# A change to a kernel

A Trainium2 kernel in raw Bass. Each change is traced through the code before it is run; then its result is given, and at the end why.

## The inputs

From the reference program:

~~~python
kernel_name = 'mk_gnn_resnorm_d4_gnn_r8_17ee26'
~~~

The reference program's inputs, by name, type and shape:

~~~text
x: float32 [6250, 64]
src: int32 [200000]
dst: int32 [200000]
edge_attr_32: float32 [200000, 32]
edge_attr_4: float32 [200000, 4]
edge_type_33: int32 [200000]
edge_type_64: int32 [200000]
L0_gnn_w1: float32 [32, 32]
L0_gnn_b1: float32 [32]
L0_gnn_w2: float32 [32, 1024]
L0_gnn_b2: float32 [1024]
L1_gnn_weight: float32 [8, 64, 64]
L1_gnn_w_comp: float32 [64, 8]
L1_gnn_loop_weight: float32 [64, 64]
L1_gnn_bias: float32 [64]
L2_gnn_weight: float32 [64, 64]
L2_gnn_bias: float32 [64]
L3_gnn_relation_emb: float32 [32, 64]
~~~

## The kernel

This version passes the check below. Parts that the changes do not touch are left out, as marked.

~~~python
from contextlib import ExitStack
import concourse.bass as bass
from concourse import mybir
ALU = mybir.AluOpType
ACT = mybir.ActivationFunctionType
F32 = mybir.dt.float32
I32 = mybir.dt.int32
U32 = mybir.dt.uint32
BF16 = mybir.dt.bfloat16
AX = mybir.AxisListType.X
P = 128
N, D, E = 6250, 64, 200000
# ... lines 13 to 15 left out
EP = 125
ET = E // EP
GS = 2 * P
BG = 8
BT = 2 * BG
NG = -(-(E + NC * (GS - 1)) // GS)
NB = -(-NG // BG)
NB += NB % 2
NG = NB * BG
NT = NG * 2
SLOTS = NG * GS
MUL, HID, SH, NBAS, NREL1 = 16, 32, 4, 8, 64
NREL3 = 32
HP = 3 * HID
RA = HP + 16
R_SH, R_SRC, R_LANE, R_COEF = HP, HP + 4, HP + 5, HP + 8
RB = 4
# ... lines 33 to 40 left out
CBITS = (NC - 1).bit_length()
PACK = 24 // CBITS
SEED = 2
class Chain:
    def __init__(self, eng, sem):
        self.eng, self.sem, self.n = eng, sem, 0
    def step(self, ins):
        self.n += 1
        ins.then_inc(self.sem, 1)
    def sync(self):
        self.eng.wait_ge(self.sem, self.n)
    def do(self, ins):
        self.step(ins)
        self.sync()
# ... lines 55 to 57 left out
def hold(eng, turn, sem, val):
    eng.wait_ge(sem, val)
    eng.sem_inc(turn, 1)
def alloc(nc, ctx):
    def sb(name, shape, dt=F32):
        return ctx.enter_context(nc.sbuf_tensor(name, shape, dt))
    def ps(name, shape, dt=F32):
        return ctx.enter_context(nc.psum_tensor(name, shape, dt))
    def sem(name):
        return ctx.enter_context(nc.semaphore(name))
    return sb, ps, sem
def rank_phase(nc, g, x, src, dst, rec_a, rec_b):
    with ExitStack() as ctx:
        sb, ps, sem = alloc(nc, ctx)
# ... lines 72 to 76 left out
        ones = g["ones_et"]
# ... lines 78 to 91 left out
        iota_done = sem("iota_done")
        fill_done = sem("fill_done")
        loaded = sem("loaded")
# ... lines 95 to 106 stand in the diff
            imprecise = dict(allow_small_or_imprecise_dtypes=True)
            pool.iota(g["row"][:, :], [[1, P]], base=0, channel_multiplier=0, **imprecise).then_inc(iota_done, 1)
            pool.iota(g["lane"][:, :], [[1, 1]], base=0, channel_multiplier=1, **imprecise).then_inc(iota_done, 1)
            pool.iota(gidx[:, :], [[1, NG]], base=0, channel_multiplier=0, **imprecise).then_inc(iota_done, 1)
            f = fill[:, :].rearrange("p (n r) -> p n r", r=RA)
            pool.memset(f[:, :, 0:R_LANE], 0.0).then_inc(fill_done, 1)
            pool.memset(f[:, :, R_LANE:R_LANE + 1], -1.0).then_inc(fill_done, 1)
            pool.memset(f[:, :, R_LANE + 1:RA], 0.0).then_inc(fill_done, 1)
# ... lines 115 to 118 left out
        def _(sp):
            for k, a in enumerate((dst, src)):
                sp.dma_start(raw[k][:, :], a).then_inc(loaded, 16)
            sp.wait_ge(x_zeroed, 1)
            full = (NC - 1) * P
            sp.dma_start(g["x"][:, 0:NC - 1, :], x[0:full, :].rearrange("(c p) d -> p c d", p=P)).then_inc(loaded, 16)
            sp.dma_start(g["x"][0:LAST, NC - 1, :], x[full:N, :]).then_inc(loaded, 16)
# ... lines 126 to 130 left out
            with sp.Fori(0, m_a) as m:
                sp.dma_start(ra[:, bass.ds(m, 1), :], fill[:, :]).then_inc(filled, 16)
            with sp.Fori(0, m_b) as m:
                sp.dma_start(rb[:, bass.ds(m, 1), :], fill_b[:, :]).then_inc(filled, 16)
            sp.wait_ge(filled, 16 * (m_a + m_b))
            sp.wait_ge(loaded, 64)
        @block.tensor
        def _(pe):
            pe.wait_ge(counted, 1)
            pe.matmul(p_small[0:NC, 0:1], count[:, :], g["ones"][0:EP, 0:1], start=True, stop=True).then_inc(totals, 1)
            pe.wait_ge(grouped, 1)
            pe.matmul(p_small[0:NC, 1:2], g["tri_in"][0:NC, 0:NC], gcol[:, 0:1], start=True, stop=True).then_inc(placed, 1)
            pe.matmul(p_offs[0:EP, 0:NC], g256[:, 0:EP], g["tri"][0:NC, 0:NC], start=True, stop=False)
            pe.matmul(p_offs[0:EP, 0:NC], g["tri"][0:EP, 0:EP], count[:, :], start=False, stop=True).then_inc(placed, 1)
            pe.wait_ge(compared, 1)
            for h in range(2):
                pe.matmul(p_map[:, h, 0:NG // 2], g["ones"][0:NC, 0:1], cmp[:, h * (NG // 2):(h + 1) * (NG // 2)],
                          start=True, stop=True).then_inc(mapped, 1)
        @block.vector
        def _(dve):
# ... lines 151 to 158 left out
            dve.wait_ge(loaded, 64)
# ... lines 160 to 172 left out
                    ch.do(dve.tensor_scalar(mask[:, :], high[:, :], g["row"][0:EP, bass.ds(c, 1)], 0.0, ALU.is_equal, ALU.add,
                                            accum_out=count[:, bass.ds(c, 1)]))
# ... lines 175 to 180 left out
                ch.do(dve.tensor_scalar(g256[:, :], g["ones"][0:NC, :], gcol[:, 0:1], float(GS), ALU.mult, ALU.mult))
# ... lines 182 to 197 left out
                ch.do(dve.scalar_tensor_tensor(out=g["map"][k][:, :], in0=four[:, :, 1], scalar=float(2 ** CBITS),
                                               in1=four[:, :, 0], op0=ALU.mult, op1=ALU.add))
                ch.restart()
                with dve.Fori(0, NC) as c:
                    ch.do(dve.tensor_scalar(mask[:, :], high[:, :], g["row"][0:EP, bass.ds(c, 1)], None, ALU.is_equal))
# ... lines 203 to 206 left out
def stage_phase(nc, g, type33, stage_b):
    with ExitStack() as ctx:
        sb, _, sem = alloc(nc, ctx)
# ... lines 210 to 212 left out
        staged = sb("staged_b", [EP, ET, RB])
        loaded, chain_s, packed, stored = (sem("st_" + n) for n in ("loaded", "chain", "packed", "stored"))
        block = ctx.enter_context(nc.Block())
        @block.sync
        def _(sp):
            sp.dma_start(t33[:, :], type33).then_inc(loaded, 16)
            sp.wait_ge(packed, 1)
            sp.dma_start(stage_b[:, :, :], staged[:, :, :]).then_inc(stored, 16)
            sp.wait_ge(stored, 16)
        @block.vector
        def _(dve):
# ... lines 224 to 227 left out
            dve.wait_ge(loaded, 16)
            ch.do(dve.tensor_scalar(rel[:, :], t33[:, :], -1.0, None, ALU.add))
            ch.do(dve.tensor_scalar(neg[:, :], rel[:, :], 0.0, float(NREL3), ALU.is_lt, ALU.mult))
            ch.do(dve.tensor_tensor(staged[:, :, 2], rel[:, :], neg[:, :], ALU.add))
            dve.sem_inc(packed, 1)
def scatter_phase(nc, g, ea_t, ea4, type64, w1, b1, w_comp, rec_a):
    with ExitStack() as ctx:
        sb, ps, sem = alloc(nc, ctx)
        C = 16
        NBLK = ET // C
        W = C * EP
        K_ONE = NREL1 + HID
        K_ALL = K_ONE + 1
        M_ALL = HID + NBAS
        w_all = sb("w_all", [K_ALL, M_ALL])
        zeros = sb("zeros", [P, P], BF16)
        scrap = sb("scrap", [1, 2, HID])
        kinds = [sb(f"kinds{q}", [K_ALL, W]) for q in range(2)]
        t64 = [sb(f"t64_{q}", [NREL1, W], I32) for q in range(2)]
        rec = [sb(f"rec{q}", [EP, C, RA]) for q in range(2)]
        hid = [sb(f"hid{q}", [EP, C, HID]) for q in range(2)]
        rest = sb("hid_rest", [EP, C, HID])
# ... lines 250 to 255 left out
        mask, run, order = sb("s_mask", [EP, ET]), sb("s_run", [EP, ET]), sb("s_order", [EP, ET])
        count, offs = sb("s_count", [EP, NC + 1]), sb("s_offs", [EP, NC + 1])
        gi, gcol = sb("s_gi", [NC, 2], I32), sb("s_gcol", [NC, 2])
# ... lines 259 to 266 stand in the diff
        sh_loaded = [sem(f"sh_loaded{q}") for q in range(2)]
        sent = [sem(f"sent{q}") for q in range(2)]
        ready = sem("s_ready")
        chain_s = sem("s_chain")
        typed = sem("typed")
        hots = sem("hots")
# ... lines 273 to 276 left out
        turn = sem("s_turn")
        block = ctx.enter_context(nc.Block())
        @block.sync
        def _(sp):
            sp.wait_ge(w_zeroed, 1)
            sp.dma_start(w_all[0:NREL1, HID:M_ALL], w_comp).then_inc(loaded, 16)
            sp.dma_start(w_all[NREL1:K_ONE, 0:HID], w1).then_inc(loaded, 16)
            sp.dma_start(w_all[K_ONE:K_ALL, 0:HID], b1).then_inc(loaded, 16)
            with sp.Fori(0, NBLK // 2) as it:
                for q in range(2):
# ... lines 287 to 291 left out
                    sp.dma_start(rec[q][:, :, R_SH:R_SH + SH], ea4[:, bass.ds(b * C, C), :]).then_inc(sh_loaded[q], 16)
        @block.gpsimd
        def _(pool):
            for q in range(2):
                pool.dma_start(scrap[:, q, :], b1).then_inc(sent[q], 16)
            with pool.Fori(0, NBLK // 2) as it:
                for q in range(2):
# ... lines 299 to 302 left out
                    for j in range(C):
                        pool.indirect_dma_start(rec_a[:, :], bass.IndirectOffsetOnAxis(ap=slot[q][:, j:j + 1], axis=0),
                                                rec[q][:, j, :], None).then_inc(sent[q], 16)
# ... lines 306 to 308 left out
        def _(pe):
            pe.wait_ge(ready, 1)
            pe.wait_ge(loaded, 48)
            for k in range(2):
                pe.matmul(p_deg[k][:, 0:NC], zeros[:, :], zeros[:, 0:NC], start=True, stop=False, skip_group_check=True)
            pe.sem_inc(edges_done, SEED)
            pe.sem_inc(deg_done, 1)
            def blocks(it):
                for q in range(2):
# ... lines 318 to 321 left out
                    for j in range(C):
                        ins = pe.matmul(p_all[q][0:EP, j // 8, (j % 8) * M_ALL:(j % 8 + 1) * M_ALL], kinds[q][:, j * EP:(j + 1) * EP],
                                        w_all[:, :], start=True, stop=True)
                    ins.then_inc(edges_done, 1)
                    hold(pe, turn, hots, b + 1)
                    for k in range(2):
                        for j in range(C):
                            ins = pe.matmul(p_deg[k][:, 0:NC], ohl[:, k, j, :], ohh[:, k, j, :], start=False,
                                            stop=False, skip_group_check=True)
                    ins.then_inc(deg_done, 1)
# ... lines 332 to 365 left out
        def _(dve):
# ... lines 367 to 370 left out
            ch.step(dve.tensor_copy(p_row[:, 0:P], g["row"][:, :]))
# ... lines 372 to 377 left out
            lane3 = p_row[0:EP, 0:P].unsqueeze(1).broadcast_to([EP, C, P])
# ... lines 379 to 381 left out
                ch.do(dve.tensor_scalar(mask[:, :], high[:, :], g["row"][0:EP, bass.ds(c, 1)], 0.0, ALU.is_equal, ALU.add,
                                        accum_out=count[:, bass.ds(c, 1)]))
            def order_node(c):
                ch.do(dve.tensor_scalar(mask[:, :], high[:, :], g["row"][0:EP, bass.ds(c, 1)], None, ALU.is_equal))
# ... lines 386 to 395 left out
                ch.do(dve.tensor_scalar(g256[:, :], g["ones"][0:NC, :], gcol[:, 0:1], float(GS), ALU.mult, ALU.mult))
# ... lines 397 to 412 left out
                ch.do(dve.scalar_tensor_tensor(out=g["map"][1][:, :], in0=four[:, :, 1], scalar=float(2 ** CBITS),
                                               in1=four[:, :, 0], op0=ALU.mult, op1=ALU.add))
# ... lines 415 to 456 left out
def shared(g, names):
    for n in names:
        if n not in g["sems"]:
            g["sems"][n] = g["top"].enter_context(g["nc"].semaphore(n))
    return [g["sems"][n] for n in names]
def clear_shared(nc, sems):
# ... lines 463 to 467 left out
def bc(ap, shape):
    return ap.broadcast_to(shape)
# ... lines 470 to 474 left out
def norm_phase(nc, g, upd, scale, table, tag, bias=None, relu=False):
    with ExitStack() as ctx:
        sb, ps, sem = alloc(nc, ctx)
# ... lines 478 to 480 left out
        both = shared(g, ("n_chain", "var_done", "root_done", "x_done"))
# ... lines 482 to 516 left out
def times_phase(nc, g, src, weight, width, dst, tag, w=None):
    with ExitStack() as ctx:
        sb, ps, sem = alloc(nc, ctx)
        K = 7
        stage = sb("stage" + tag, [P, K, D])
        turned = sb("turned" + tag, [D, 8, P])
        w = sb("w" + tag, [D, width]) if w is None else w
        p_turn = ps("p_turn" + tag, [D, 8, P])
        p_out = ps("p_out" + tag, [P, 512])
        loaded = sem("t_loaded" + tag)
        both = shared(g, ("staged", "turn_done", "copied", "out_done", "kept", "t_turn"))
        staged, turn_done, copied, out_done, kept, turn = both
# ... lines 529 to 531 left out
        def _(sp):
            if weight is not None:
                sp.dma_start(w[:, :], weight).then_inc(loaded, 16)
            else:
                sp.sem_inc(loaded, 16)
            sp.wait_ge(loaded, 16)
        @block.vector
        def _(dve):
            dve.sem_inc(kept, 1)
            with dve.Fori(0, NC // K) as i:
                hold(dve, turn, kept, i + 1)
                dve.tensor_copy(stage[:, :, :], src[:, bass.ds(i * K, K), 0:D]).then_inc(staged, 1)
                hold(dve, turn, out_done, i + 1)
                dve.tensor_copy(dst[:, bass.ds(i * K, K), 0:width],
                                p_out[:, 0:K * width].rearrange("p (k d) -> p k d", d=width)).then_inc(kept, 1)
        @block.tensor
        def _(pe):
            pe.wait_ge(loaded, 16)
            with pe.Fori(0, NC // K) as i:
                hold(pe, turn, staged, i + 1)
                for k in range(K):
                    ins = pe.transpose(p_turn[:, k, :], stage[:, k, :], g["ident"][:, :])
                ins.then_inc(turn_done, 1)
                hold(pe, turn, copied, i + 1)
                for k in range(K):
                    ins = pe.matmul(p_out[:, k * width:(k + 1) * width], turned[:, k, :], w[:, :], start=True, stop=True)
                ins.then_inc(out_done, 1)
        @block.scalar
        def _(act):
            with act.Fori(0, NC // K) as i:
                hold(act, turn, turn_done, i + 1)
                act.activation(turned[:, 0:K, :], p_turn[:, 0:K, :], ACT.Copy).then_inc(copied, 1)
# ... lines 564 to 569 left out
def chunks(eng, gmap, word):
    v = eng.value_load(gmap[0:1, bass.ds(word, 1)], min_val=0, max_val=2 ** (CBITS * PACK) - 1)
    regs = [eng.to_reg((v >> (CBITS * f)) & (2 ** CBITS - 1)) for f in range(PACK)]
    return [eng.bass.s_assert_within(eng.snap(r), 0, NC - 1,
                                     skip_runtime_bounds_check_because="the map's entries are made with a minimum with NC - 1")
            for r in regs]
def add_groups(dve, ch, chunk, acc, part):
    for k, c in enumerate(chunk):
        at = acc[:, bass.ds(c, 1), :]
        ch.do(dve.tensor_tensor(at, at, part(k), ALU.add))
def product_phase(nc, g, x, w2, b2, rec_a, stage_b, rec_b, acc):
    with ExitStack() as ctx:
        sb, ps, sem = alloc(nc, ctx)
        COLS = 4 * MUL * MUL
        KH = HID + 1
        SB = ET // BT
        w2s, w_rest = sb("w2s", [KH, COLS]), sb("w_rest", [KH, COLS])
        w_part = [sb(f"w_part{k}", [KH, COLS], BF16) for k in range(3)]
        w_stack = [sb(f"w_stack{k}", [3 * KH, COLS], BF16) for k in range(2)]
        K3 = 3 * HID
        ident_b = sb("l0_ident_b", [P, P], BF16)
        rec = [sb(f"l0_rec{q}", [P, BT, RA]) for q in range(2)]
        idx = [sb(f"l0_idx{q}", [P, BT], U32) for q in range(2)]
        rcb = [sb(f"l0_rcb{q}", [EP, BT, RB]) for q in range(2)]
        hot = [sb(f"l0_hot{q}", [P, BT, P]) for q in range(2)]
        xg = [sb(f"l0_xg{q}", [P, BT, D]) for q in range(2)]
        feat = [sb(f"feat{q}", [P, BT, 6, MUL]) for q in range(2)]
# ... lines 597 to 604 stand in the diff
        loaded, rec_in = sem("l0_loaded"), [sem(f"rec_in{q}") for q in range(2)]
        gathered = [sem(f"l0_gathered{q}") for q in range(2)]
        rcb_in, rcb_sent = [sem(f"rcb_in{q}") for q in range(2)], [sem(f"rcb_sent{q}") for q in range(2)]
# ... lines 608 to 613 stand in the diff
        def _(sp):
            sp.dma_start(w2s[0:HID, :], w2).then_inc(loaded, 16)
            sp.dma_start(w2s[HID:HID + 1, :], b2).then_inc(loaded, 16)
            sp.wait_ge(w_split, 1)
            for k, parts in enumerate(((0, 1, 2), (0, 1, 0))):
                for i, part in enumerate(parts):
                    sp.dma_start(w_stack[k][i * HID:(i + 1) * HID, :], w_part[part][0:HID, :]).then_inc(w_stacked, 16)
                    sp.dma_start(w_stack[k][K3 + i:K3 + i + 1, :], w_part[part][HID:KH, :]).then_inc(w_stacked, 16)
# ... lines 622 to 627 stand in the diff
                sp.dma_start(rcb[q][:, :, :], stage_b[:, q * BT:(q + 1) * BT, :]).then_inc(rcb_in[q], 16)
            with sp.Fori(0, SB // 2 - 1) as it:
                for q in range(2):
# ... lines 631 to 633 left out
            with sp.Fori(SB // 2 - 1, NB // 2) as it:
# ... lines 635 to 637 left out
        def _(pool):
            ch = Chain(pool, pc)
            def one(it, q, scattering):
                b = it * 2 + q
                hold(pool, turn, rec_in[q], it * 16 + 16)
                ch.step(pool.tensor_copy(idx[q][:, :], rec[q][:, :, R_SRC]))
                ch.step(pool.tensor_copy(g["src_a"][:, bass.ds(b * BT, BT)], rec[q][:, :, R_SRC]))
                ch.step(pool.tensor_copy(g["lane_a"][:, bass.ds(b * BT, BT)], rec[q][:, :, R_LANE]))
# ... lines 646 to 650 left out
                f, r = feat[q], rec[q]
                x0 = xg[q][:, :, 0:MUL]
                x1 = xg[q][:, :, MUL:D].rearrange("p t (u i) -> p t u i", i=3)
# ... lines 654 to 666 stand in the diff
                    hold(pool, turn, rcb_in[q], it * 16 + 16)
                    for j in range(BT):
                        pool.indirect_dma_start(rec_b[:, :], bass.IndirectOffsetOnAxis(ap=rcb[q][:, j, 3:4].bitcast(U32), axis=0),
                                                rcb[q][:, j, :], None).then_inc(rcb_sent[q], 16)
            with pool.Fori(0, SB // 2) as it:
                for q in range(2):
                    one(it, q, True)
            with pool.Fori(SB // 2, NB // 2) as it:
                for q in range(2):
                    one(it, q, False)
            for q in range(2):
                pool.wait_ge(rcb_sent[q], 16 * BT * (SB // 2))
# ... lines 679 to 694 stand in the diff
                hold(pe, turn, kept, b * Q + (k + SEED))
                for j in range(4):
                    part = rec[q][:, 4 * k + j, 0:HP].bitcast(BF16)
                    pe.transpose(p_turn[:, j, 0, :],
                                 part[:, 0:3 * HID], ident_b[:, :])
                    ins = pe.transpose(p_turn[:, j, 1, :], part[:, 3 * HID:6 * HID], ident_b[:, :])
                ins.then_inc(turned, 1)
            def tile(b, j):
                hold(pe, turn, tile_done, b * BT + (3 if j == 0 else j if j < 3 else j + 1))
                for i in range(2):
                    for h in range(2):
                        ins = pe.matmul(p_rad[j % 3][:, h * 512:(h + 1) * 512], hid_t[j // 4 % 2][0:K3 + 3 * (1 - i), j % 4, i, :],
                                        w_stack[i][0:K3 + 3 * (1 - i), h * 512:(h + 1) * 512], start=(i == 0), stop=(i == 1))
                ins.then_inc(rad_done, 1)
            def first_tiles(b, q, trip):
                hold(pe, turn, rec_in[q], trip * 16 + 16)
                turn_quad(b, q, 0)
                hold(pe, turn, kept, b * Q + (1 + SEED))
# ... lines 713 to 716 left out
            def body(b, q, it, left):
                for j in range(3, BT):
                    if j % 4 == 0:
                        hold(pe, turn, kept, b * Q + (j // 4 + 1 + SEED))
                    tile(b, j)
                    if j % 4 == 0 and j + 4 < BT:
                        turn_quad(b, q, j // 4 + 1)
# ... lines 724 to 732 stand in the diff
        @block.vector
        def _(dve):
            ch = Chain(dve, chain_s)
            alpha = (2.0 * MUL) ** -0.5
            ch.step(dve.tensor_copy(ident_b[:, :], g["ident"][:, :]))
            for q in range(2):
# ... lines 739 to 746 stand in the diff
            ch.do(dve.tensor_copy(w_part[1][:, :], w_rest[:, :]))
            ch.do(dve.tensor_tensor(w_part[2][:, :], w_rest[:, :], w_part[1][:, :], ALU.subtract))
# ... lines 749 to 760 stand in the diff
                f, o = feat[q], prod[j % 3]
                ch.step(dve.tensor_tensor(o[:, 0:48, :].rearrange("p (a w) u -> p a w u", a=3), w[:, 0:3],
                                          bc(f[:, j, 0:3, :].unsqueeze(2), [P, 3, MUL, MUL]), ALU.mult))
# ... lines 764 to 772 stand in the diff
                products(b, q, 0)
# ... lines 774 to 810 stand in the diff
                    first_tiles(b + 1, 1 - q, add)
                else:
                    for k in range(BG):
                        add(k)
                        ch.sync()
# ... lines 816 to 822 stand in the diff
            all_blocks(dve, NB, body)
            ch.do(dve.tensor_scalar(g["inv_out"][:, :], g["deg"][1][:, :], 1.0, None, ALU.max))
            ch.do(dve.reciprocal(g["inv_out"][:, :], g["inv_out"][:, :]))
def quad_blocks(eng, blocks, body):
    with eng.Fori(0, blocks // 4 - 1) as it:
# ... lines 828 to 831 left out
def relation_phase(nc, g, table, rec_a, z):
    with ExitStack() as ctx:
        sb, ps, sem = alloc(nc, ctx)
        idx = [sb(f"l1_idx{u}", [P, BT], U32) for u in range(4)]
        coef = [sb(f"coef{u}", [P, BT, NBAS]) for u in range(4)]
        hot = [sb(f"l1_hot{q}", [P, BT, P]) for q in range(2)]
        xg = [sb(f"l1_xg{u}", [P, BT, D]) for u in range(4)]
        outer = [sb(f"outer{k}", [P, 2, NBAS, D]) for k in range(3)]
        p_sum = [ps(f"l1_sum{k}", [P, NBAS * D]) for k in range(4)]
# ... lines 841 to 844 left out
        both = shared(g, ["h_" + n for n in ("row_ready", "coef_ready", "coef_used", "idx_ready", "hot_done", "outer_done", "sum_done",
                                             "turn", "chain", "added")])
        row_ready, coef_ready, coef_used, idx_ready, hot_done, outer_done, sum_done, turn, chain_s, added = both
        ctx.callback(clear_shared, nc, both)
# ... lines 849 to 851 left out
        def _(sp):
            sp.sem_inc(coef_ready, 4)
            with sp.Fori(0, NB // 4) as it:
                for u in range(4):
                    b = it * 4 + u
                    sp.wait_ge(coef_ready, b + 1)
                    for k in range(2):
                        sp.dma_start(coef[u][:, :, :].rearrange("p (n k) r -> p n k r", k=2)[:, :, k, :],
                                     ra[:, bass.ds(b * BG, BG), k, R_COEF:RA]).then_inc(coef_in[u], 16)
        @block.scalar
        def _(act):
            act.activation(p_row[:, 0:P], g["row"][:, :], ACT.Copy).then_inc(row_ready, 1)
            with act.Fori(0, NB // 4) as it:
                for u in range(4):
# ... lines 866 to 868 left out
                    act.activation(p_coef[u % 2][:, 0:BT * NBAS].rearrange("p (t n) -> p t n", n=NBAS), coef[u][:, :, :], ACT.Copy).then_inc(coef_ready, 1)
# ... lines 870 to 880 left out
        def _(pe):
            pe.sem_inc(sum_done, SEED)
            with pe.Fori(0, NB // 2) as it:
                for q in range(2):
                    b = it * 2 + q
                    hold(pe, turn, hot_done, b + 1)
                    for k in range(BG):
                        hold(pe, turn, outer_done, b * BG + (k + 1))
                        hold(pe, turn, added, b * BG + (k + 1))
                        for j in range(2):
                            ins = pe.matmul(p_sum[k % 4][:, :], hot[q][:, 2 * k + j, :],
                                            outer[k % 3][:, j, :, :].rearrange("p b d -> p (b d)"), start=(j == 0), stop=(j == 1))
                        ins.then_inc(sum_done, 1)
        @block.vector
        def _(dve):
# ... lines 896 to 900 left out
            dve.sem_inc(coef_used, SEED)
            dve.sem_inc(added, 4)
            dve.wait_ge(row_ready, 1)
            lane3 = bc(p_row[:, 0:P].unsqueeze(1), [P, BT, P])
            def hots(q, b):
                ch.do(dve.tensor_tensor(hot[q][:, :, :], lane3, bc(g["lane_a"][:, bass.ds(b * BT, BT)].unsqueeze(2), [P, BT, P]),
                                        ALU.is_equal))
                dve.sem_inc(hot_done, 1)
            def body(b, u, it, left):
                chunk = []
                def add(k):
                    dve.wait_ge(sum_done, b * BG + (k + 1 + SEED))
# ... lines 913 to 917 left out
                for k in range(BG):
# ... lines 919 to 921 left out
                    if k % PACK == 0:
                        chunk.extend(chunks(dve, g["map"][0], b * (BG // PACK) + k // PACK))
# ... lines 924 to 934 left out
                if left == 2:
                    dve.tensor_copy(idx[u][:, :], g["src_a"][:, bass.ds((b + 4) * BT, BT)]).then_inc(idx_ready, 1)
                if left:
                    hots((u + 1) % 2, b + 1)
                for k in (BG - 2, BG - 1):
# ... lines 940 to 944 left out
            hots(0, 0)
            ch.restart()
            quad_blocks(dve, NB, body)
def basis_phase(nc, g, z, wt, acc):
    with ExitStack() as ctx:
        sb, ps, sem = alloc(nc, ctx)
        K = NBAS * D // P
        w = sb("basis_w", [P, K, D])
        stage = sb("b_stage", [P, K, P])
# ... lines 954 to 961 stand in the diff
            sp.dma_start(w[:, :, :], wt.rearrange("(k p) d -> p k d", p=P)).then_inc(loaded, 16)
            sp.wait_ge(loaded, 16)
        @block.vector
        def _(dve):
            dve.sem_inc(kept, 1)
            with dve.Fori(0, NC) as i:
                hold(dve, turn, kept, i + 1)
                dve.tensor_copy(stage[:, :, :].rearrange("p k d -> p (k d)").unsqueeze(1), z[:, bass.ds(i, 1), :]).then_inc(staged, 1)
                hold(dve, turn, out_done, i + 1)
                at = acc[:, bass.ds(i, 1), :]
                dve.tensor_tensor(at, at, p_out[:, :].unsqueeze(1), ALU.add).then_inc(kept, 1)
        @block.tensor
        def _(pe):
            pe.wait_ge(loaded, 16)
            with pe.Fori(0, NC) as i:
                hold(pe, turn, staged, i + 1)
                for k in range(K):
                    ins = pe.transpose(p_turn[:, k, :], stage[:, k, :], g["ident"][:, :])
                ins.then_inc(turn_done, 1)
                hold(pe, turn, copied, i + 1)
                for k in range(K):
                    ins = pe.matmul(p_out[:, :], turned[:, k, :], w[:, k, :], start=(k == 0), stop=(k == K - 1))
                ins.then_inc(out_done, 1)
        @block.scalar
        def _(act):
            with act.Fori(0, NC) as i:
                hold(act, turn, turn_done, i + 1)
                act.activation(turned[:, :, :], p_turn[:, :, :], ACT.Copy).then_inc(copied, 1)
def bias_phase(nc, g, bias, row, tag):
    with ExitStack() as ctx:
        _, _, sem = alloc(nc, ctx)
# ... lines 993 to 995 left out
        def _(sp):
            sp.dma_start(row[:, :], bias.broadcast_to([P, D])).then_inc(done, 16)
            sp.wait_ge(done, 16)
def spread_phase(nc, g, table, acc):
    with ExitStack() as ctx:
        sb, ps, sem = alloc(nc, ctx)
        idx = [sb(f"l2_idx{u}", [P, BT], U32) for u in range(4)]
        hot = [sb(f"l2_hot{q}", [P, BT, P]) for q in range(2)]
        xg = [sb(f"l2_xg{u}", [P, BT, D]) for u in range(4)]
        p_sum = [ps(f"l2_sum{q}", [P, BG, D]) for q in range(2)]
        p_row = ps("l2_row", [P, 512])
        gathered = [sem(f"l2_gathered{u}") for u in range(4)]
        both = shared(g, ["h_" + n for n in ("row_ready", "idx_ready", "hot_done", "sum_done", "added", "turn", "chain")])
        row_ready, idx_ready, hot_done, sum_done, added, turn, chain_s = both
# ... lines 1010 to 1012 left out
        def _(act):
            act.activation(p_row[:, 0:P], g["row"][:, :], ACT.Copy).then_inc(row_ready, 1)
            for u in range(4):
                act.activation(idx[u][:, :], g["src_a"][:, u * BT:(u + 1) * BT], ACT.Copy).then_inc(idx_ready, 1)
            with act.Fori(0, NB // 4 - 1) as it:
                for u in range(4):
                    b = it * 4 + u
                    hold(act, turn, sum_done, b + 1)
                    act.activation(idx[u][:, :], g["src_a"][:, bass.ds((b + 4) * BT, BT)], ACT.Copy).then_inc(idx_ready, 1)
# ... lines 1022 to 1031 left out
        def _(pe):
            with pe.Fori(0, NB // 4) as it:
                for u in range(4):
# ... lines 1035 to 1038 left out
                    for j in range(BT):
                        ins = pe.matmul(p_sum[u % 2][:, j // 2, :], hot[u % 2][:, j, :], xg[u][:, j, :], start=(j % 2 == 0),
# ... lines 1041 to 1043 left out
        def _(dve):
# ... lines 1045 to 1049 left out
            lane3 = bc(p_row[:, 0:P].unsqueeze(1), [P, BT, P])
            def hots(q, b):
                ch.do(dve.tensor_tensor(hot[q][:, :, :], lane3,
                                        bc(g["lane_a"][:, bass.ds(b * BT, BT)].unsqueeze(2), [P, BT, P]), ALU.is_equal))
                dve.sem_inc(hot_done, 1)
            def body(b, u, it, left):
                if left:
                    hots((u + 1) % 2, b + 1)
                chunk = [c for w in range(BG // PACK) for c in chunks(dve, g["map"][0], b * (BG // PACK) + w)]
# ... lines 1059 to 1065 left out
def scale_phase(nc, g, h, table):
    with ExitStack() as ctx:
        _, _, sem = alloc(nc, ctx)
        stored = sem("sc_stored")
        both = shared(g, ("n_chain", "var_done", "root_done", "x_done"))
# ... lines 1071 to 1093 left out
        _, _, sem = alloc(nc, ctx)
# ... lines 1095 to 1103 left out
        _, _, sem = alloc(nc, ctx)
# ... lines 1105 to 1110 left out
def load_src_order(nc, g, rec_b, rel_emb, rel_tab, rel_t):
    with ExitStack() as ctx:
        sb, ps, sem = alloc(nc, ctx)
        rec = sb("b_rec", [P, NG, 2, RB])
        sq = sb("rel_sq", [NREL3, D])
        p_rel = ps("p_rel", [D, NREL3])
        rec_in, rel_in = sem("ld_rec_in"), sem("ld_rel_in")
        both = shared(g, ("n_chain", "var_done", "root_done", "x_done"))
        chain_s, squared, rooted, turned = both
# ... lines 1120 to 1151 left out
def point_phase(nc, g, tab, parts, table, tag):
    with ExitStack() as ctx:
        sb, ps, sem = alloc(nc, ctx)
# ... lines 1155 to 1158 left out
        both = shared(g, ("pt_chain", "pt_squared", "pt_rooted", "pt_warped", "pt_done"))
# ... lines 1160 to 1203 left out
def rows_phase(nc, g, rel_tab, rel_parts, lane_rel, rows_l, rows_r, list_i, list_e):
    with ExitStack() as ctx:
        sb, ps, sem = alloc(nc, ctx)
# ... lines 1207 to 1213 left out
        both = shared(g, ("n_chain", "var_done", "root_done", "x_done"))
        turned, chain_s, staged, split = both
# ... lines 1216 to 1218 left out
        def _(pe):
            for k, name in enumerate(("lane_b", "rel_b")):
                for c in range(n):
                    ins = pe.transpose(p_rows[k][:, c, :], g[name][:, c * P:(c + 1) * P], g["ident_b"][:, :])
# ... lines 1223 to 1254 left out
def hop_phase(nc, g, parts, rel_parts, lane_rel, rows_l, rows_r, list_i, list_e, table, acc, tag):
    with ExitStack() as ctx:
        sb, ps, sem = alloc(nc, ctx)
# ... lines 1258 to 1263 left out
        hot = [sb(f"h_hot{k}" + tag, [P, HP8, P]) for k in range(3)]
# ... lines 1265 to 1275 left out
        p_sum = [ps(f"h_sum{k}" + tag, [P, BG, D]) for k in range(2)]
        p_row = ps("h_row" + tag, [P, 512])
        gathered = [sem(f"h_gathered{q}" + tag) for q in range(2)]
        both = shared(g, ["h_" + n for n in ("hot_done", "edge_hot", "picked", "taken", "rel_taken", "sum_done", "tails_used", "tails_read", "ends_used",
                                             "turn", "row_ready", "chain", "asked", "told", "relu_done", "added", "scaled",
                                             "rows_in0", "rows_in1", "rows_in2", "idx_in0", "idx_in1", "ends_in0", "ends_in1")])
# ... lines 1282 to 1417 left out
        def _(dve):
# ... lines 1419 to 1439 left out
            def hots(q, b, m):
                z = slice(m * HP8, m * HP8 + HP8)
                if m >= 3:
                    dve.wait_ge(sum_done, b * (2 * HU) + (m - 2))
                ch.do(tt(hot[m % 3][:, :, :], lane3, bc(ends[q][:, 0, z].unsqueeze(2), [P, HP8, P]), ALU.is_equal))
                dve.sem_inc(edge_hot, 1)
# ... lines 1446 to 1470 left out
            def body(b, q, it, left):
# ... lines 1472 to 1602 left out
                chunk = []
# ... lines 1604 to 1642 left out
def unit_phase(nc, g, acc, ent, ent_from, ent_to, tab, tag):
    with ExitStack() as ctx:
        sb, ps, sem = alloc(nc, ctx)
        sq = sb("u_sq" + tag, [P, NC, D])
        t = sb("u_t" + tag, [P, 3, NC])
        kept = sem("u_kept" + tag)
        both = shared(g, ("u_chain", "u_squared", "u_rooted", "u_done"))
# ... lines 1650 to 1681 left out
        _, _, sem = alloc(nc, ctx)
# ... lines 1683 to 1690 left out
        _, _, sem = alloc(nc, ctx)
# ... lines 1692 to 1698 left out
def run(nc, x, src, dst, ea_t, ea4, type33, type64, w1, b1, w2, b2, wt, w_comp, loop_w, bias1, w_l2, bias2, rel_emb, out):
# ... lines 1700 to 1709 left out
    with ExitStack() as top:
        sb, _, _ = alloc(nc, top)
# ... lines 1712 to 1714 left out
        with ExitStack() as early:
# ... lines 1716 to 1736 left out
            bias = sbe("bias", [P, D])
# ... lines 1738 to 1794 left out
def kernel(**inputs):
# ... lines 1796 to 1800 left out
    laid = [
        ("x", a["x"]), ("src", a["src"].reshape(EP, ET)), ("dst", a["dst"].reshape(EP, ET)),
        ("ea_t", a["edge_attr_32"].reshape(EP, ET, HID).transpose(2, 1, 0).reshape(HID, E)),
# ... lines 1804 to 1811 stand in the diff
    ]
    nc = _bacc.Bacc("TRN2", target_bir_lowering=False, num_devices=1, dynamic_dma_scratch_size=8192)
    arrays, args = {}, []
# ... lines 1815 to 1823 left out
~~~

## The check

Each version is built for the chip and then run in the instruction-level simulator with its race detector on. The run must end, and the outputs must be finite and agree with the reference within bounds. A version can fail by a data race, a semaphore race, a deadlock, NaN or inf, wrong values, a read of memory that it has not written, or a refusal by the build. The simulator fills memory that was never written with NaN and refuses most reads of bytes that still belong to an earlier tile.

## Change 1, to the kernel above

~~~diff
--- before.py
+++ after.py
@@ -95,12 +95,9 @@
         x_zeroed = sem("x_zeroed")
         filled = sem("filled")
         chain_s = sem("rank_chain")
-        counted = sem("counted")
-        totals = sem("totals")
-        grouped = sem("grouped")
-        placed = sem("placed")
-        compared = sem("compared")
-        mapped = sem("mapped")
+        both = shared(g, ("counted", "totals", "grouped", "placed", "compared", "mapped"))
+        counted, totals, grouped, placed, compared, mapped = both
+        ctx.callback(clear_shared, nc, both)
         block = ctx.enter_context(nc.Block())
         @block.gpsimd
         def _(pool):
@@ -259,8 +256,10 @@
         g256, cmp, maps = sb("s_g256", [NC, P]), sb("s_cmp", [NC, NG]), sb("s_maps", [1, NG])
         p_mix = ps("s_mix", [P, 512])
         MAP0 = 64
-        counted, totals, grouped, placed, compared, mapped, kept_map = (
-            sem("s_" + n) for n in ("counted", "totals", "grouped", "placed", "compared", "mapped", "kept_map"))
+        kept_map = sem("s_kept_map")
+        both = shared(g, ("counted", "totals", "grouped", "placed", "compared", "mapped"))
+        counted, totals, grouped, placed, compared, mapped = both
+        ctx.callback(clear_shared, nc, both)
         loaded = sem("s_loaded")
         w_zeroed = sem("s_w_zeroed")
         in_loaded = [sem(f"in_loaded{q}") for q in range(2)]
@@ -597,8 +596,8 @@
         vec = sb("vec", [P, BT, 3 * MUL])
         hid_t = [sb(f"hid_t{q}", [3 * KH, 4, 2, P], BF16) for q in range(2)]
         prod = [sb(f"prod{k}", [P, 96, MUL]) for k in range(3)]
-        red = sb("red", [P, BT, 96])
-        msg = sb("msg", [P, BT, D])
+        red = [sb(f"red{q}", [P, BT, 96]) for q in range(2)]
+        msg = sb("msg", [P, BT, 3 * MUL])
         p_turn = ps("l0_turn", [K3, 4, 2, P], BF16)
         p_rad = [ps(f"p_rad{q}", [P, COLS]) for q in range(3)]
         p_sum = ps("l0_sum", [P, BG, D])
@@ -608,6 +607,7 @@
         turned, kept, rad_done, tile_done, msg_done, sum_done, rec_used, w_done, turn, chain_s, pc, feat_done, w_split, w_stacked, added = (
             sem("l0_" + n) for n in ("turned", "kept", "rad_done", "tile_done", "msg_done", "sum_done",
                                      "rec_used", "w_done", "turn", "chain", "pool_chain", "feat_done", "w_split", "w_stacked", "added"))
+        away, hot_done = sem("l0_away"), sem("l0_hot_done")
         block = ctx.enter_context(nc.Block())
         ra = rec_a.rearrange("(n p k) r -> p n (k r)", p=P, k=2)
         @block.sync
@@ -622,6 +622,7 @@
             def load(it, q):
                 b = it * 2 + q
                 sp.wait_ge(rec_used, b + 1)
+                sp.wait_ge(hot_done, b + 1)
                 sp.dma_start(rec[q][:, :, :].rearrange("p (n k) r -> p n (k r)", k=2),
                              ra[:, bass.ds(b * BG, BG), :]).then_inc(rec_in[q], 16)
             for q in range(2):
@@ -654,13 +655,13 @@
                 sh0, sh1 = r[:, :, R_SH:R_SH + 1], r[:, :, R_SH + 1:R_SH + SH]
                 v4 = vec[:, :, :].rearrange("p t (u i) -> p t u i", i=3)
                 ch.step(pool.tensor_tensor(v4, x1, bc(sh1.unsqueeze(2), [P, BT, MUL, 3]), ALU.mult))
-                ch.step(pool.tensor_tensor(f[:, :, 0, :], x0, bc(sh0, [P, BT, MUL]), ALU.mult))
-                ch.step(pool.tensor_copy(f[:, :, 2, :], x0))
+                ch.step(pool.tensor_tensor(f[:, :, 2, :], x0, bc(sh0, [P, BT, MUL]), ALU.mult))
+                ch.step(pool.tensor_copy(f[:, :, 1, :], x0))
                 for i in range(3):
                     ch.step(pool.tensor_tensor(f[:, :, 3 + i, :], x1[:, :, :, i], bc(sh0, [P, BT, MUL]), ALU.mult))
                 ch.sync()
-                ch.do(pool.tensor_tensor(f[:, :, 1, :], v4[:, :, :, 0], v4[:, :, :, 1], ALU.add))
-                ch.do(pool.tensor_tensor(f[:, :, 1, :], f[:, :, 1, :], v4[:, :, :, 2], ALU.add))
+                ch.do(pool.tensor_tensor(f[:, :, 0, :], v4[:, :, :, 0], v4[:, :, :, 1], ALU.add))
+                ch.do(pool.tensor_tensor(f[:, :, 0, :], f[:, :, 0, :], v4[:, :, :, 2], ALU.add))
                 pool.sem_inc(feat_done, 1)
                 ch.restart()
                 if scattering:
@@ -679,16 +680,30 @@
         @block.scalar
         def _(act):
             act.sem_inc(kept, SEED)
-            with act.Fori(0, NB) as b:
-                for k in range(BT // 4):
-                    hold(act, turn, turned, b * (BT // 4) + k + 1)
-                    hold(act, turn, rad_done, b * BT + 4 * k + 1)
-                    act.activation(hid_t[k % 2][0:K3, :, :, :], p_turn[:, :, :, :], ACT.Copy).then_inc(kept, 1)
+            act.sem_inc(hot_done, SEED)
+            def hots(b, q, it):
+                hold(act, turn, rec_in[q], it * 16 + 16)
+                hold(act, turn, sum_done, b + 1)
+                for j in range(BT):
+                    ins = act.activation(hot[q][:, j, :], g["row"][:, :], ACT.Abs, scale=-1.0, bias=rec[q][:, j, R_LANE:R_LANE + 1])
+                ins.then_inc(away, 1)
+                hold(act, turn, away, b + 1)
+                act.activation(hot[q][:, :, :], hot[q][:, :, :], ACT.Relu, scale=-1.0, bias=g["ones"][:, 0:1]).then_inc(hot_done, 1)
+            with act.Fori(0, NB // 2) as it:
+                for q in range(2):
+                    b = it * 2 + q
+                    for k in range(BT // 4):
+                        hold(act, turn, turned, b * (BT // 4) + k + 1)
+                        hold(act, turn, rad_done, b * BT + 4 * k + 1)
+                        act.activation(hid_t[k % 2][0:K3, :, :, :], p_turn[:, :, :, :], ACT.Copy).then_inc(kept, 1)
+                        if k == 1:
+                            hots(b, q, it)
         @block.tensor
         def _(pe):
             pe.wait_ge(w_done, 1)
             pe.wait_ge(w_stacked, 12 * 16)
             pe.sem_inc(added, 1)
+            pe.sem_inc(sum_done, SEED)
             pe.sem_inc(rad_done, 5)
             Q = BT // 4
             def turn_quad(b, q, k):
@@ -724,9 +739,11 @@
                 if left:
                     first_tiles(b + 1, 1 - q, it + q)
                 hold(pe, turn, msg_done, b + 1)
+                hold(pe, turn, hot_done, b + 1 + SEED)
                 hold(pe, turn, added, b + 1)
                 for j in range(BT):
-                    ins = pe.matmul(p_sum[:, j // 2, :], hot[q][:, j, :], msg[:, j, :], start=(j % 2 == 0), stop=(j % 2 == 1))
+                    pe.matmul(p_sum[:, j // 2, :], hot[q][:, j, :], red[q][:, j, 2 * MUL:6 * MUL], start=(j % 2 == 0), stop=False)
+                    ins = pe.matmul(p_sum[:, j // 2, MUL:D], hot[q][:, j, :], msg[:, j, :], start=False, stop=(j % 2 == 1))
                 ins.then_inc(sum_done, 1)
             first_tiles(0, 0, 0)
             all_blocks(pe, NB, body)
@@ -739,8 +756,9 @@
                 ch.step(dve.memset(hid_t[q][K3:K3 + 3, :, :, :], 1.0))
             ch.step(dve.memset(acc[:, :, :], 0.0))
             dve.wait_ge(loaded, 32)
-            ch.step(dve.tensor_scalar(w2s[:, 0:MUL * MUL], w2s[:, 0:MUL * MUL], alpha, None, ALU.mult))
-            ch.step(dve.tensor_scalar(w2s[:, MUL * MUL:COLS], w2s[:, MUL * MUL:COLS], alpha * 3.0 ** -0.5, None, ALU.mult))
+            for a in range(4):
+                path = slice(a * MUL * MUL, (a + 1) * MUL * MUL)
+                ch.step(dve.tensor_scalar(w2s[:, path], w2s[:, path], alpha if a == 2 else alpha * 3.0 ** -0.5, None, ALU.mult))
             ch.sync()
             ch.do(dve.tensor_copy(w_part[0][:, :], w2s[:, :]))
             ch.do(dve.tensor_tensor(w_rest[:, :], w2s[:, :], w_part[0][:, :], ALU.subtract))
@@ -749,12 +767,8 @@
             dve.sem_inc(w_split, 1)
             ch.restart()
             dve.sem_inc(w_done, 1)
-            lane3 = bc(g["row"][:, :].unsqueeze(1), [P, BT, P])
             dve.sem_inc(tile_done, 3)
             dve.sem_inc(rec_used, SEED)
-            def hots(q, trip):
-                dve.wait_ge(rec_in[q], trip * 16 + 16)
-                ch.step(dve.tensor_tensor(hot[q][:, :, :], lane3, bc(rec[q][:, :, R_LANE:R_LANE + 1], [P, BT, P]), ALU.is_equal))
             def products(b, q, j):
                 dve.wait_ge(rad_done, b * BT + (j + 1 + 5))
                 w = p_rad[j % 3][:, :].rearrange("p (a w u) -> p a w u", a=4, u=MUL)
@@ -764,9 +778,9 @@
                 ch.step(dve.tensor_tensor(o[:, 48:96, :].rearrange("p (w i) u -> p w i u", i=3),
                                           bc(w[:, 3].unsqueeze(2), [P, MUL, 3, MUL]),
                                           bc(f[:, j, 3:6, :].unsqueeze(1), [P, MUL, 3, MUL]), ALU.mult))
-            def reduce(j, behind):
+            def reduce(j, q, behind):
                 dve.wait_ge(chain_s, ch.n - behind)
-                ch.step(dve.tensor_reduce(red[:, j, :], prod[j % 3][:, :, :], AX, ALU.add))
+                ch.step(dve.tensor_reduce(red[q][:, j, :], prod[j % 3][:, :, :], AX, ALU.add))
             EARLY = BG + 2
             def first_tiles(b, q, add=lambda k: None):
                 dve.wait_ge(feat_done, b + 1)
@@ -774,37 +788,36 @@
                 products(b, q, 1)
                 dve.wait_ge(chain_s, ch.n - 2)
                 dve.sem_inc(tile_done, 1)
-                reduce(0, 2)
+                reduce(0, q, 2)
                 dve.wait_ge(chain_s, ch.n - 1)
                 dve.sem_inc(tile_done, 1)
                 for j in range(2, EARLY):
                     products(b, q, j)
-                    reduce(j - 1, 2)
+                    reduce(j - 1, q, 2)
                     dve.wait_ge(chain_s, ch.n - 1)
                     dve.sem_inc(tile_done, 1)
                     add(j - 2)
             def body(b, q, it, left):
+                chunk = []
                 for j in range(EARLY, BT):
                     products(b, q, j)
-                    reduce(j - 1, 2)
+                    reduce(j - 1, q, 2)
                     dve.wait_ge(chain_s, ch.n - 1)
                     dve.sem_inc(tile_done, 1)
-                reduce(BT - 1, 0)
-                chunk = [c for w in range(BG // PACK) for c in chunks(dve, g["map"][0], b * (BG // PACK) + w)]
+                    if j >= BT - BG // PACK:
+                        chunk.extend(chunks(dve, g["map"][0], b * (BG // PACK) + (j - (BT - BG // PACK))))
+                reduce(BT - 1, q, 0)
                 ch.sync()
                 sh1 = rec[q][:, :, R_SH + 1:R_SH + SH]
-                m1 = msg[:, :, MUL:D].rearrange("p t (w i) -> p t w i", i=3)
-                ch.step(dve.tensor_tensor(msg[:, :, 0:MUL], red[:, :, 0:MUL], red[:, :, MUL:2 * MUL], ALU.add))
-                ch.do(dve.tensor_tensor(m1, bc(red[:, :, 32:48].unsqueeze(3), [P, BT, MUL, 3]),
-                                        bc(sh1.unsqueeze(2), [P, BT, MUL, 3]), ALU.mult))
+                m1 = msg[:, :, :].rearrange("p t (w i) -> p t w i", i=3)
+                ch.step(dve.tensor_tensor(m1, bc(red[q][:, :, MUL:2 * MUL].unsqueeze(3), [P, BT, MUL, 3]),
+                                          bc(sh1.unsqueeze(2), [P, BT, MUL, 3]), ALU.mult))
+                ch.do(dve.tensor_tensor(red[q][:, :, 2 * MUL:3 * MUL], red[q][:, :, 2 * MUL:3 * MUL], red[q][:, :, 0:MUL], ALU.add))
                 dve.sem_inc(rec_used, 1)
-                ch.do(dve.tensor_tensor(msg[:, :, MUL:D], msg[:, :, MUL:D], red[:, :, 48:96], ALU.add))
                 dve.sem_inc(msg_done, 1)
-                if left:
-                    hots(1 - q, it + q)
                 def add(k):
                     if k == 0:
-                        dve.wait_ge(sum_done, b + 1)
+                        dve.wait_ge(sum_done, b + 1 + SEED)
                     at = acc[:, bass.ds(chunk[k], 1), :]
                     ch.step(dve.tensor_tensor(at, at, p_sum[:, k:k + 1, :], ALU.add))
                 if left:
@@ -816,7 +829,6 @@
                 ch.sync()
                 dve.sem_inc(added, 1)
                 ch.restart()
-            hots(0, 0)
             first_tiles(0, 0)
             ch.sync()
             ch.restart()
@@ -954,8 +966,10 @@
         turned = sb("b_turned", [P, K, P])
         p_turn = ps("b_turn", [P, K, P])
         p_out = ps("b_out", [P, D])
-        loaded, staged, turn_done, copied, out_done, kept, turn = (sem("b_" + n) for n in (
-            "loaded", "staged", "turn_done", "copied", "out_done", "kept", "turn"))
+        loaded = sem("b_loaded")
+        both = shared(g, ("staged", "turn_done", "copied", "out_done", "kept", "t_turn"))
+        staged, turn_done, copied, out_done, kept, turn = both
+        ctx.callback(clear_shared, nc, both)
         block = ctx.enter_context(nc.Block())
         @block.sync
         def _(sp):
@@ -1804,8 +1818,8 @@
         ("ea4", a["edge_attr_4"].reshape(EP, ET, SH)), ("type33", a["edge_type_33"].reshape(EP, ET)),
         ("type64", a["edge_type_64"].reshape(EP, ET).T.reshape(1, E)),
         ("w1", a["L0_gnn_w1"]), ("b1", a["L0_gnn_b1"].reshape(1, HID)),
-        ("w2", a["L0_gnn_w2"].reshape(HID, 4, MUL, MUL)[:, [0, 3, 1, 2]].transpose(0, 1, 3, 2).reshape(HID, 4 * MUL * MUL)),
-        ("b2", a["L0_gnn_b2"].reshape(4, MUL, MUL)[[0, 3, 1, 2]].transpose(0, 2, 1).reshape(1, 4 * MUL * MUL)),
+        ("w2", a["L0_gnn_w2"].reshape(HID, 4, MUL, MUL)[:, [3, 1, 0, 2]].transpose(0, 1, 3, 2).reshape(HID, 4 * MUL * MUL)),
+        ("b2", a["L0_gnn_b2"].reshape(4, MUL, MUL)[[3, 1, 0, 2]].transpose(0, 2, 1).reshape(1, 4 * MUL * MUL)),
         ("wt", a["L1_gnn_weight"].reshape(NBAS * D, D)), ("w_comp", a["L1_gnn_w_comp"]), ("loop_w", a["L1_gnn_loop_weight"]),
         ("bias1", a["L1_gnn_bias"].reshape(1, D)), ("w_l2", a["L2_gnn_weight"]), ("bias2", a["L2_gnn_bias"].reshape(1, D)),
         ("rel_emb", a["L3_gnn_relation_emb"]),
~~~

### Trace

1. The hunks in order.
- `rank_phase`: six semaphores become `shared(...)` with a `clear_shared` callback.
- `scatter_phase`: the same six names are shared; `kept_map` stays private.
- `product_phase` memory: `red` becomes two buffers and `msg` shrinks to 48 columns. New semaphores are `away` and `hot_done`.
- SP `load`: one more wait, on `hot_done`.
- Pool: `feat` slots 0, 1, 2 are permuted.
- ScalarE: builds `hot` with Abs then Relu, and its loop is split by `q`.
- PE: `sum_done` is seeded, a `hot_done` wait is added, and there are two matmuls per `j` into `p_sum`.
- DVE: weight scaling per path, `hots` removed, `red[q]`, `chunks` moved earlier, message finish shortened.
- `basis_phase`: six semaphores shared with `times_phase`.
- Host: path order of `w2` and `b2` changes from [0,3,1,2] to [3,1,0,2].

2. Shared semaphores. Could a count left by `rank_phase` satisfy `pe.wait_ge(counted, 1)`-style waits in `scatter_phase`? `ctx.callback(clear_shared, nc, both)` is registered before `nc.Block()` is entered, so at exit the block closes first and the clear follows. The body of `clear_shared` is left out, but `relation_phase` reuses `h_` names with the same call in the same place. `basis_phase` takes exactly the six names of `times_phase` and keeps its own `b_loaded`. Its counts start from zero plus `dve.sem_inc(kept, 1)`. Two more names are allocated in the product phase; the total cannot be formed from what is printed.

3. Path algebra. Does the new order still match?
- Old: a=0 was path 0 with x0·sh0, a=1 was path 3 with the dot product, a=2 was path 1 with x0, a=3 was path 2.
- New: a=0 is path 3, and `f[:, :, 0, :]` receives the dot product. a=1 is path 1, and slot 1 receives x0. a=2 is path 0, and slot 2 receives x0·sh0. a=3 stays path 2 with slots 3 to 5.
- Scaling: `alpha if a == 2 else alpha * 3.0 ** -0.5` gives path 0 the plain alpha, as before. Slices of 256 cover all 1024 columns, bias row included.

4. Message columns. `red[q][:, j, 2 * MUL:6 * MUL]` is columns 32 to 95, 64 wide. Columns 32:48 become path 0 plus path 3 through the in-place add, and 48:96 hold path 2. `msg` is red[16:32]·sh1, 48 wide, and goes to `p_sum[:, j // 2, MUL:D]`, also 48 wide. The result equals the old scalar and vector parts. The in-place add touches 32:48 and 0:16 while `m1` reads 16:32, so the two do not overlap.

5. PSUM accumulation. `p_sum` is 8·64·4 = 2048 bytes, one bank. For k=0: j=0 starts over columns 0:64, the second matmul adds onto 16:64, and j=1 adds twice more with start False. Then j=2 starts and clears bits over the whole bank. Does that lose slot 0? The Trainium skill's PSUM page says `first_mm` clears bits and not data, and slot 0 receives nothing more. Bits for 16:64 of each slot were set by that slot's own first matmul, so the narrower one adds.
The stop flag falls only on the 16:64 range, so 0:16 never names a stop. On the chip that page gives `last_mm` no observable effect. Whether the group check, which `skip_group_check` shows to exist, follows the bank or the exact range is not visible. This remains a residual risk.

6. One-hot values. Abs gives |lane − row|, with bias `rec[q][:, j, R_LANE:R_LANE+1]` as a [P,1] fp32 operand. Relu then gives max(0, 1 − that): 1 on equality and 0 at integer distance of at least 1. Padding lane −1 is at distance 1 or more from rows 0 to 127, so it gives 0. The ScalarE page lists Abs and Relu as filler in every table set. `g["ones"][:, 0:1]` was filled for earlier phases; its allocation scope is left out.

7. Order inside `hots`. Relu reads all 16 Abs outputs, but only the last Abs increments `away`. The skill's PSUM page calls the ScalarE queue strict FIFO, though this alone is not stated as completion order. Each Abs writes a separate 128-column strip, and the wait `hold(act, turn, away, b + 1)` covers the last directly. The earlier fifteen rest on a pipeline that streams and finishes in turn. The DVE chain's `ch.n - behind` waits depend on the same property of a compute engine. This closes with a small remainder.

8. WAR on `hot[q]` and `rec[q]`. `sum_done` is seeded with 2. Block 0 waits for 1 and block 1 for 2, both met by the seed. Block 2 waits for 3, reached by the sum of block 0, the last reader of `hot[0]`. Middle block 50 waits for 51 = 2 + 49, the sum of block 48. For `load`, block 2 waits `hot_done` ≥ 3 = SEED plus block 0's Relu, which follows its reads of `rec[0]`. PE waits `b + 1 + SEED`, so block 0 needs 3, its own Relu. The DVE wait moves to `b + 1 + SEED` consistently. `rec_in[q]` cannot run ahead of ScalarE's wait, because the next load of that slot needs this block's `hot_done`.

9. The removed DVE `hots` also waited on `rec_in`. DVE still reads `rec[q]` for `sh1`. Before that, `dve.wait_ge(feat_done, b + 1)` follows Pool's `hold(pool, turn, rec_in[q], ...)`, and Pool increments after `ch.do`. The data is ordered through Pool.

10. `red` and `msg` reuse. In body(b), `first_tiles(b + 1, 1 - q, add)` writes `red[1-q]`, last read by sum(b−1). DVE waited for that sum in body(b−1)'s `add(0)`. Meanwhile sum(b) reads `red[q]`, which is not rewritten until body(b+1) starts block b+2, after body(b)'s `add(0)` waited sum(b). `msg` is next written in body(b+1), also after that wait. `msg_done` follows `ch.do`, whose full chain wait covers `m1` too.

11. Deadlock. ScalarE enters hots(b) after `kept` for quad 1, needing sum(b−2). PE issues that sum at the end of body(b−2), while quad 1 of block b is turned in body(b), so the sum precedes it in PE order. PE needs only `kept` from ScalarE to proceed through body(b), and hots(b) waits on nothing later. At the tail, block NB−1 needs sum(NB−3) and its own record, both already on their way. On the first trip PE seeds `sum_done` before its loop, without waiting on ScalarE.

12. DVE chain and chunks. NC=49 (6 bits) gives PACK 4, so `BG // PACK` is 2. The new condition holds at j=14 and 15, words 0 and 1, giving eight entries before `add` uses them. In `first_tiles`, `ch.n - 2` still leaves only the last product pair outstanding, and removing the `hots` step shifts no relative count.

13. Space. Net growth is 6144 − 1024 = 5120 bytes per partition. The persistent tensors are left out, so no total can be formed. PSUM stays at 1 + 6 + 1 banks.

14. Weighing. No certain fault was met. The riskiest new access is ScalarE's overwrite of `hot[q]` while PE may read it, closed by `hold(act, turn, sum_done, b + 1)` with the seed of 2. The accumulation group's uneven stop comes next, then the unseen scope of `g["ones"]` and the SBUF total. The forecast is a pass.

Verdict before the run: it passes the check (chance of passing: 77 in 100).

### Result

The version passed the check. It also gave the right result on a Trainium2 chip.

## Why change 1 passed

A near version failed with a data race:

~~~text
RaceCondition: Single-core race (core 0)
WRITE(red) without proper synchronization with prior op READ(red) which is PE instruction #4939, but this WRITE is only synchronized with PE instructions through #4934.
Prior Instruction I-2077 :  PE Matmult out=[dt.float32@l0_sum_set:[[512, 128], [1, 64]]] in=[dt.float32@red_set+32:[[1536, 128], [1, 64]], dt.float32@l0_hot0_set:[[2048, 128], [1, 128]]] start_tensor_calc=True stop_tensor_calc=False tile_size=(128, 128) tile_position=(0, 0) 
[cut]
~~~

From that version to this one (the hunks that bear on the fault; 3 others are left out):

~~~diff
--- before.py
+++ after.py
@@ -598,5 +597,5 @@
         hid_t = [sb(f"hid_t{q}", [3 * KH, 4, 2, P], BF16) for q in range(2)]
         prod = [sb(f"prod{k}", [P, 96, MUL]) for k in range(3)]
-        red = sb("red", [P, BT, 96])
+        red = [sb(f"red{q}", [P, BT, 96]) for q in range(2)]
         msg = sb("msg", [P, BT, 3 * MUL])
         p_turn = ps("l0_turn", [K3, 4, 2, P], BF16)
@@ -744,5 +743,5 @@
                 hold(pe, turn, added, b + 1)
                 for j in range(BT):
-                    pe.matmul(p_sum[:, j // 2, :], hot[q][:, j, :], red[:, j, 2 * MUL:6 * MUL], start=(j % 2 == 0), stop=False)
+                    pe.matmul(p_sum[:, j // 2, :], hot[q][:, j, :], red[q][:, j, 2 * MUL:6 * MUL], start=(j % 2 == 0), stop=False)
                     ins = pe.matmul(p_sum[:, j // 2, MUL:D], hot[q][:, j, :], msg[:, j, :], start=False, stop=(j % 2 == 1))
                 ins.then_inc(sum_done, 1)
@@ -780,7 +779,7 @@
                                           bc(w[:, 3].unsqueeze(2), [P, MUL, 3, MUL]),
                                           bc(f[:, j, 3:6, :].unsqueeze(1), [P, MUL, 3, MUL]), ALU.mult))
-            def reduce(j, behind):
+            def reduce(j, q, behind):
                 dve.wait_ge(chain_s, ch.n - behind)
-                ch.step(dve.tensor_reduce(red[:, j, :], prod[j % 3][:, :, :], AX, ALU.add))
+                ch.step(dve.tensor_reduce(red[q][:, j, :], prod[j % 3][:, :, :], AX, ALU.add))
             EARLY = BG + 2
             def first_tiles(b, q, add=lambda k: None):
@@ -790,10 +789,10 @@
                 dve.wait_ge(chain_s, ch.n - 2)
                 dve.sem_inc(tile_done, 1)
-                reduce(0, 2)
+                reduce(0, q, 2)
                 dve.wait_ge(chain_s, ch.n - 1)
                 dve.sem_inc(tile_done, 1)
                 for j in range(2, EARLY):
                     products(b, q, j)
-                    reduce(j - 1, 2)
+                    reduce(j - 1, q, 2)
                     dve.wait_ge(chain_s, ch.n - 1)
                     dve.sem_inc(tile_done, 1)
@@ -803,16 +802,16 @@
                 for j in range(EARLY, BT):
                     products(b, q, j)
-                    reduce(j - 1, 2)
+                    reduce(j - 1, q, 2)
                     dve.wait_ge(chain_s, ch.n - 1)
                     dve.sem_inc(tile_done, 1)
                     if j >= BT - BG // PACK:
                         chunk.extend(chunks(dve, g["map"][0], b * (BG // PACK) + (j - (BT - BG // PACK))))
-                reduce(BT - 1, 0)
+                reduce(BT - 1, q, 0)
                 ch.sync()
                 sh1 = rec[q][:, :, R_SH + 1:R_SH + SH]
                 m1 = msg[:, :, :].rearrange("p t (w i) -> p t w i", i=3)
-                ch.step(dve.tensor_tensor(m1, bc(red[:, :, MUL:2 * MUL].unsqueeze(3), [P, BT, MUL, 3]),
+                ch.step(dve.tensor_tensor(m1, bc(red[q][:, :, MUL:2 * MUL].unsqueeze(3), [P, BT, MUL, 3]),
                                           bc(sh1.unsqueeze(2), [P, BT, MUL, 3]), ALU.mult))
-                ch.do(dve.tensor_tensor(red[:, :, 2 * MUL:3 * MUL], red[:, :, 2 * MUL:3 * MUL], red[:, :, 0:MUL], ALU.add))
+                ch.do(dve.tensor_tensor(red[q][:, :, 2 * MUL:3 * MUL], red[q][:, :, 2 * MUL:3 * MUL], red[q][:, :, 0:MUL], ALU.add))
                 dve.sem_inc(rec_used, 1)
                 dve.sem_inc(msg_done, 1)
~~~

It could most easily have broken at the new direct PE read `red[q][:, j, 2 * MUL:6 * MUL]`. In `body(b)`, DVE calls `first_tiles(b + 1, 1 - q, add)`. That runs `reduce(0, q, 2)` and the first loop reduce before `add(0)` reaches `dve.wait_ge(sum_done, b + 1 + SEED)`. Two buffers keep this right: those early writes go to `red[1-q]`, last read by the sum of block b−1, which `add(0)` in `body(b-1)` already awaited.

The near version had one `red`. Its message names a matmul reading `red_set+32` into the start of `l0_sum` with `start_tensor_calc=True`. That is j=0, since j=1 would begin at 96+32=128. The unnamed write is likely `reduce(0, 2)` for the next block, overwriting row 0. The `rad_done` wait in `products` cannot cover it, because PE issues the next block's first tiles before this block's sum.

Before the change PE read `msg`, rewritten only in the next body after the `sum_done` wait, while `red` was read by DVE alone.

The deciding rule, from the message and code, is that a write must be synchronized past the last PE read of those bytes. The pass and the chip run agree.

The trace in hindsight. Step 10 decided it and traced the right buffer; step 14 ranked `hot[q]` as riskier, although the near failure was on `red`.

Step 11 is false twice. "quad 1 of block b is turned in body(b)": printed `body` turns quads 2 and 3 (j=4 gives 4//4+1=2), so quad 1 falls to left-out lines. "PE needs only `kept` from ScalarE": it also holds on `hot_done`, at `b + 1 + SEED`. No cycle follows, since hots(b) needs the sum of b−2, earlier in PE order.

Recounts hold: 6144−1024=5120 bytes, eight PSUM banks, chunks at j=14 and 15. The pass settles the stop-flag, SBUF-space and `g["ones"]` doubts. Step 2 rested on the unseen body of `clear_shared`.

To carry over. When a matmul starts reading a DVE buffer directly instead of a staged copy, find the first DVE write to it for the next block and check that a wait on that matmul's completion precedes it. If the wait comes later, as with `add(0)` here, check that the early writes go to another buffer whose last read was already awaited.
